# A change to a kernel

A Trainium2 kernel in raw Bass. Each change is traced through the code before it is run; then its result is given, and at the end why.

## The inputs

From the reference program:

~~~python
kernel_name = 'mk_gnn_resnorm_d4_gnn_r32_f0f7fb'
~~~

The reference program's inputs, by name, type and shape:

~~~text
x: float32 [3125, 64]
src: int32 [103125]
dst: int32 [103125]
edge_attr_3: float32 [103125, 3]
edge_attr_32: float32 [103125, 32]
edge_attr_64: float32 [103125, 64]
edge_weight: float32 [103125]
L0_gnn_w_proj: float32 [4, 64, 64]
L0_gnn_radial_score: float32 [4, 64]
L0_gnn_tangential_score: float32 [4, 64]
L0_gnn_radial_distance_scale: float32 []
L0_gnn_w_out: float32 [64, 64]
L1_gnn_w_l: float32 [3, 64, 64]
L1_gnn_b_l: float32 [3, 64]
L1_gnn_w_r: float32 [3, 64, 64]
L1_gnn_gamma: float32 [3, 64]
L1_gnn_beta: float32 [3, 64]
L1_gnn_w_res: float32 [64, 64]
L1_gnn_b_res: float32 [64]
L1_gnn_w_fc: float32 [64, 64]
L1_gnn_b_fc: float32 [64]
L2_gnn_WQ: float32 [64, 64]
L2_gnn_bQ: float32 [64]
L2_gnn_WK: float32 [64, 64]
L2_gnn_bK: float32 [64]
L2_gnn_WV: float32 [64, 64]
L2_gnn_bV: float32 [64]
L2_gnn_WO: float32 [64, 64]
L2_gnn_bO: float32 [64]
L2_gnn_We1: float32 [32, 32]
L2_gnn_be1: float32 [32]
L2_gnn_We2: float32 [32, 8]
L2_gnn_be2: float32 [8]
~~~

## The kernel

This version passes the check below. Parts that the changes do not touch are left out, as marked.

~~~python
import concourse.bass as bass
from concourse import mybir
from contextlib import ExitStack, contextmanager
F32 = mybir.dt.float32
BF16 = mybir.dt.bfloat16
F16 = mybir.dt.float16
I32 = mybir.dt.int32
ALU = mybir.AluOpType
ACT = mybir.ActivationFunctionType
AX = mybir.AxisListType.X
RMAX = bass.bass_isa.ReduceOp.max
P = 128
N, E, F = 3125, 103125, 64
NW = 25
NP = NW * P
FULLW, RESTW = N // P, N % P
H0, H2, DK = 4, 8, 8
# ... lines 18 to 20 left out
TAN = PAIR + 1
ED = 32
U = 5
TILES = -(-E // P)
TAIL0 = TILES * P - E
G = 3
TURN = 2 * G
TT = TILES + TURN
CH = -(-TT // P)
HW = 2 * NW
Q, QN = 4, 16
# ... lines 32 to 34 left out
TURN_BIT, TILE_BIT = 15, 10
# ... lines 36 to 42 left out
BANK = 512
class Phase:
# ... lines 45 to 50 left out
        done = self.ctx.__exit__(*a)
# ... lines 52 to 55 left out
    def sb(self, name, shape, dt=F32):
        return self.ctx.enter_context(self.nc.sbuf_tensor(f"{self.name}_{name}", shape, dt))
    def ps(self, name, shape, dt=F32):
        return self.ctx.enter_context(self.nc.psum_tensor(f"{self.name}_{name}", shape, dt))
    def sem(self, name):
        self.sems.append(self.nc.alloc_semaphore(f"{self.name}_{name}"))
        return self.sems[-1]
class Borrowed(Phase):
    def __init__(self, nc, name, flat, start=0):
        super().__init__(nc, name)
        self.flat, self.at = flat, start
    def sb(self, name, shape, dt=F32):
# ... lines 68 to 82 left out
    def __init__(self, eng, sem, base=0):
        self.eng, self.sem, self.n, self.base = eng, sem, 0, base
# ... lines 85 to 91 left out
_IDENT = {}
def node_linear(nc, ph, tag, src, weights, fin, fout, bias, dst, scale=None):
# ... lines 94 to 103 left out
            def _(pool):
                with pool.Fori(0, NW // U) as i:
                    pool.wait_ge(s_turned_ps, i + 1)
                    pool.tensor_copy(staged[:, :, :], src[:, bass.ds(i * U, U), 0:fin]).then_inc(s_staged, 1)
# ... lines 108 to 123 left out
            def _(act):
                act.sem_inc(s_turned, 1)
                act.sem_inc(s_out_ps, 1)
                with act.Fori(0, NW // U) as i:
                    act.wait_ge(s_turned_ps, i + 2)
                    act.wait_ge(s_out_ps, i + 1)
                    act.copy(turned[0:fin, :, :], turned_ps[0:fin, 0:U, :]).then_inc(s_turned, 1)
# ... lines 131 to 159 left out
def by_node(rows):
    return rows.rearrange("(w p) f -> p w f", p=P)
def build(nc, a, out):
    with Phase(nc, "all") as whole:
        sb, sem = whole.sb, whole.sem
# ... lines 165 to 168 left out
        table_q = dram("table_q", [NP, F])
# ... lines 170 to 181 left out
        flat = counts[:, :, :].rearrange("p b d -> p (b d)")
# ... lines 183 to 187 left out
        most = sb("most", [P, H0 * H2])
        def in_range(v, lo, hi, why):
            return nc.s_assert_within(v, lo, hi, skip_runtime_bounds_check_because=why)
        def least(eng, v, top):
            r = eng.alloc_register()
            eng.reg_alu(r, eng.to_reg(v), top, ALU.min)
            return in_range(eng.snap(r), 0, top, "the smaller of two")
        def is_less(eng, a, b):
            r = eng.alloc_register()
            eng.reg_alu(r, eng.to_reg(a), eng.to_reg(b), ALU.is_lt)
            return in_range(eng.snap(r), 0, 1, "a comparison")
        def at_once(eng, *values):
            for v in values:
                eng.to_reg(v)
# ... lines 202 to 207 left out
        def loop_windows(eng, body, before=None, after=None, again=None):
# ... lines 209 to 227 left out
                def _(sp):
                    if there:
                        sp.dma_start(spilled, flat).then_inc(s, 16)
                    else:
                        sp.dma_start(flat, spilled).then_inc(s, 16)
                    sp.wait_ge(s, 16)
            nc.all_engine_barrier()
        def node_iota(ph):
            iota = ph.sb("iota", [P, P])
# ... lines 237 to 240 left out
                def _(pool):
                    pool.iota(iota[:, :], [[1, P]], base=0, channel_multiplier=0,
                              allow_small_or_imprecise_dtypes=True).then_inc(s, 1)
                    pool.iota(starts[:, :], [[P, NW]], base=0, channel_multiplier=0,
                              allow_small_or_imprecise_dtypes=True).then_inc(s, 1)
                    pool.wait_ge(s, 2)
# ... lines 247 to 253 left out
                def _(sp):
                    sp.dma_start(src_i[:, :], src_kept).then_inc(s, 16)
                    sp.dma_start(dst_f[:, :], dst_kept).then_inc(s, 16)
                    sp.wait_ge(s, 32)
# ... lines 258 to 265 left out
            into = ph.sb(tag + "into", [P, P])
# ... lines 267 to 332 left out
            into = ph.sb(tag + "into", [P, P])
# ... lines 334 to 341 left out
                def match(dve, w, t, s, n):
                    dve.tensor_scalar(rel[:, :], dst_f[:, bass.ds(t, 1)],
                                      starts[:, bass.ds(w, 1)], None, ALU.subtract).then_inc(s, 1)
                    dve.wait_ge(s, n)
                    dve.tensor_scalar(into[:, :], iota[:, :], rel[:, 0:1], None, ALU.is_equal).then_inc(s, 1)
                    dve.wait_ge(s, n + 1)
# ... lines 348 to 385 left out
        with Phase(nc, "first") as first:
            src_i = first.sb("src_i", [P, TT], I32)
            dst_f = first.sb("dst_f", [P, TT])
# ... lines 389 to 572 left out
                        def _(act):
                            act.wait_ge(s_turned, 1)
                            act.copy(src_i[:, :], turn_ps[:, 0, 0:TT]).then_inc(s_copied, 1)
                            act.copy(dst_f[:, :], turn_ps[:, 1, 0:TT]).then_inc(s_copied, 1)
                            act.copy(lens[:, :], turn_ps[:, 2, 0:TT]).then_inc(s_copied, 1)
# ... lines 578 to 585 left out
                spread = ph.sb("spread", [P, A0 + 1])
# ... lines 587 to 589 left out
                s_ld, s_ch, s_less, s_exp, s_rows = (ph.sem(n) for n in ("s_ld", "s_ch", "s_less", "s_exp", "s_rows"))
# ... lines 591 to 624 left out
                    def _(pool):
                        pool.wait_ge(s_top, 1)
                        pool.partition_all_reduce(top_all[:, :, :].rearrange("p a n -> p (a n)"),
                                                  top[:, :, :].rearrange("p a n -> p (a n)"), P, RMAX).then_inc(s_all, 1)
# ... lines 629 to 651 left out
                    def _(act):
                        act.wait_ge(s_less, 2)
                        act.activation(factor_r[:, :, :], logits[:, :, 0:H0], ACT.Exp).then_inc(s_exp, 1)
                        act.activation(factor_t[:, :, :], logits[:, :, H0:A0], ACT.Exp).then_inc(s_exp, 1)
                        act.activation(weight[:, :], lens[:, :], ACT.Exp).then_inc(s_exp, 1)
            with Phase(nc, "edges0") as ph:
# ... lines 658 to 660 left out
                nodes = ph.sb("nodes", [P, P])
# ... lines 662 to 689 left out
                s_seen_dve, s_most_all = ph.sem("s_seen_dve"), ph.sem("s_most_all")
# ... lines 691 to 723 left out
                with nc.Block() as block:
# ... lines 725 to 857 left out
                    def _(act):
# ... lines 859 to 880 left out
                        with act.Fori(0, NW) as w:
                            for side in range(2):
                                hw = act.snap(2 * w + side)
                                cum, end = turn_range(act, bass.ds(hw, 1))
# ... lines 885 to 909 left out
        with Phase(nc, "heads") as first:
            mean = first.sb("mean", [P, NW, F])
            w_out = first.sb("w_out", [F, F])
            with Phase(nc, "heads0") as ph:
# ... lines 914 to 929 left out
                    ph.sem(n) for n in ("s_ld", "s_ch", "s_cast", "s_rest", "s_zero", "s_x"))
# ... lines 931 to 945 left out
                    def _(pool):
                        pool.memset(minus_half[:, :], -0.5)
                        pool.tensor_copy(ident16[:, :], ident[:, :])
                    @block.vector
                    def _(dve):
                        dve.memset(x[:, NW - 1, :], 0.0).then_inc(s_zero, 1)
                        dve.memset(msg[:, :, :], 0.0).then_inc(s_zero, 1)
                        dve.memset(msg_t[:, :], 0.0).then_inc(s_zero, 1)
                        dve.wait_ge(s_ld, 80)
                for k in range(2):
# ... lines 956 to 958 left out
                    s_part, s_cast, s_seen = ph.sem(f"s_part{k}"), ph.sem(f"s_cast{k}"), ph.sem(f"s_seen{k}")
                    s_rads = (s_rad, s_rad2)
                    with nc.Block() as block:
# ... lines 962 to 1042 left out
                        def _(pe):
# ... lines 1044 to 1048 left out
                            def turn(w):
                                pe.wait_ge(s_msg, w + 1)
                                if w:
                                    pe.wait_ge(s_turned_sb, w)
                                nc.tensor.transpose(msg_ps[:, :], msg[:, w % 2, :], ident[:, :]).then_inc(s_turned, 1)
                            for w in range(NW):
                                if w >= U:
                                    pe.wait_ge(s_tan, w - U + 1)
                                for c in range(NW):
                                    if w == 0 and c % U == 0:
                                        pe.wait_ge(s_cast, 3 * (c // U) + 3)
                                    last = nc.tensor.matmul(tan_ps[:, w % U, 0:3 * TAN], counts[:, c, w * P:(w + 1) * P],
# ... lines 1061 to 1072 left out
                    def _(pool):
                        pool.wait_ge(s_deg, 1)
                        pool.partition_all_reduce(deg_top[:, 1:2], deg_top[:, 0:1], P, RMAX).then_inc(s_deg_all, 1)
# ... lines 1076 to 1084 left out
            def exact_first_layer():
                with Borrowed(nc, "exact0", flat) as ph:
                    counts_to_dram(ph, True)
                    tables, iotas = edge_tables(ph), node_iota(ph)
                    src_i, dst_f = tables
# ... lines 1090 to 1098 left out
                    s_ld, s_idx, s_seen, s_rows, s_used, s_ch, s_neg, s_zero = (
                        ph.sem(n) for n in ("s_ld", "s_idx", "s_seen", "s_rows", "s_used", "s_ch", "s_neg", "s_zero"))
                    s_exp, s_ch2, s_ch3 = ph.sem("s_exp"), ph.sem("s_ch2"), ph.sem("s_ch3")
                    with nc.Block() as block:
                        @block.sync
                        def _(sp):
                            sp.wait_ge(s_zero, 1)
                            with nc.allow_non_contiguous_dma("single edges"):
# ... lines 1107 to 1109 left out
                                sp.dma_start(lens[:, TILES - 1:TILES],
                                             a["edge_weight"][E - P:E].rearrange("(p t) -> p t", t=1)).then_inc(s_ld, 16)
# ... lines 1112 to 1116 left out
                        def _(pool):
                            pool.sem_inc(s_used, 1)
                            with pool.Fori(0, TILES) as t:
                                pool.wait_ge(s_used, t + 1)
                                pool.sem_inc(s_seen, 1)
                                pool.tensor_copy(idx[:, :], src_i[:, bass.ds(t, 1)]).then_inc(s_idx, 1)
                                pool.wait_ge(s_idx, t + 1)
                                pool.sem_inc(s_seen, 1)
# ... lines 1125 to 1127 left out
                        def _(dve):
# ... lines 1129 to 1136 left out
                            with dve.Fori(0, TILES) as t:
                                dve.wait_ge(s_rows, 16 * (t + 1))
                                of = score[:, bass.ds(t, 1), :].squeeze(1)
                                dve.tensor_tensor(of, of, row[:, :], ALU.add).then_inc(s_used, 1)
# ... lines 1141 to 1143 left out
                        def _(dve):
                            dve.tensor_scalar(score[:, :, :], score[:, :, :], 0.0, None, ALU.min).then_inc(s_neg, 1)
                        @block.scalar
                        def _(act):
                            act.wait_ge(s_neg, 1)
                            act.activation(score[:, :, :], score[:, :, :], ACT.Exp).then_inc(s_exp, 1)
# ... lines 1150 to 1173 left out
                        def _(dve):
                            dve.tensor_tensor(mean[:, :, :], mean[:, :, :], part_mean[:, :, :], ALU.add).then_inc(s_ch3, 1)
                            dve.wait_ge(s_ch3, 1)
# ... lines 1177 to 1190 left out
                    def _(dve):
                        step = Chain(dve, s_ch2)
                        step(dve.tensor_tensor(tmp[:, :, :], mean[:, :, :], mean[:, :, :], ALU.is_equal))
                        step(dve.memset(y[:, :, :], 0.0))
                        step(dve.copy_predicated(y[:, :, :], tmp[:, :, :].bitcast(I32), mean[:, :, :]))
                        step(dve.tensor_scalar(mean[:, :, :], y[:, :, :], 3.4028234e38, -3.4028234e38, ALU.min, ALU.max))
# ... lines 1197 to 1200 left out
                    def _(pool):
                        norm.on_gpsimd(pool)
                    @block.vector
                    def _(dve):
                        step = Chain(dve, s_ch3)
                        step(dve.scalar_tensor_tensor(y[:, :, :], x[:, :, :], 2.0, y[:, :, :], ALU.mult, ALU.add))
                        norm.on_vector(step, dve, y[:, :, :], x[:, :, :], tmp[:, :, :])
        def dense_sum(tag, parts, dst):
            with Phase(nc, tag) as ph:
                sum_ps = ph.ps("sum_ps", [P, U, BANK])
                s_sum, s_out = ph.sem("s_sum"), ph.sem("s_out")
                with nc.Block() as block:
                    @block.tensor
                    def _(pe):
                        for w in range(NW):
                            if w >= U:
                                pe.wait_ge(s_out, w - U + 1)
                            for c in range(NW):
                                last = nc.tensor.matmul(sum_ps[:, w % U, 0:3 * F], counts[:, c, w * P:(w + 1) * P],
                                                        parts[:, c, :, :].rearrange("p k f -> p (k f)"),
                                                        start=(c == 0), stop=(c == NW - 1))
                            last.then_inc(s_sum, 1)
                    @block.vector
                    def _(dve):
                        for w in range(NW):
                            dve.wait_ge(s_sum, w + 1)
                            dve.tensor_reduce(dst[:, w, 0:F], sum_ps[:, w % U, 0:3 * F].rearrange("p (k f) -> p f k", k=3),
                                              AX, ALU.add).then_inc(s_out, 1)
        def sum_by_edge(tag, h, dst):
            with nc.If(nc.values_load(flags[0:1, 1:2], min_val=0, max_val=1) > 0):
                nc.all_engine_barrier()
                with Borrowed(nc, tag, flat) as ph:
                    tables, iotas = edge_tables(ph), node_iota(ph)
                    s_st = ph.sem("s_st")
                    with nc.Block() as block:
                        @block.sync
                        def _(sp):
                            with nc.allow_non_contiguous_dma("table rows"):
                                sp.dma_start(by_node(table_h), h).then_inc(s_st, 16)
                            sp.wait_ge(s_st, 16)
                    nc.all_engine_barrier()
                    edge_sums(ph, tag + "_sums", table_h, None, dst, tables, iotas)
                nc.all_engine_barrier()
            nc.end_ifs()
            nc.all_engine_barrier()
        def split3(step, dve, parts, rest, src):
            step(dve.tensor_copy(parts[:, :, 0, :], src))
# ... lines 1248 to 1251 left out
        with Phase(nc, "rounds") as ph:
# ... lines 1253 to 1260 left out
            s_ld = ph.sem("s_ld")
            with nc.Block() as block:
                @block.scalar
                def _(act):
# ... lines 1265 to 1269 left out
                    for n, name in enumerate(("L1_gnn_b_l", "L1_gnn_gamma", "L1_gnn_beta")):
# ... lines 1271 to 1284 left out
            for r in range(3):
# ... lines 1286 to 1290 left out
                    def _(dve):
                        step = Chain(dve, s_ch)
                        step(dve.tensor_tensor(cat[:, :, 0:F], cat[:, :, 0:F], over(inv_deg[:, :], F), ALU.mult))
# ... lines 1294 to 1296 left out
                with nc.Block() as block:
                    @block.gpsimd
                    def _(pool):
                        norm.on_gpsimd(pool)
# ... lines 1301 to 1314 left out
                with nc.Block() as block:
                    @block.vector
                    def _(dve):
                        step = Chain(dve, s_ch)
                        step(dve.tensor_tensor(h_in, y[:, :, :], residual, ALU.add))
                        if r < 2:
                            split3(step, dve, parts, y[:, :, :], h_in)
# ... lines 1322 to 1324 left out
            with nc.Block() as block:
                @block.gpsimd
                def _(pool):
                    norm.on_gpsimd(pool)
                @block.vector
                def _(dve):
                    step = Chain(dve, s_ch)
# ... lines 1332 to 1338 stand in the diff
            lift = layer.sb("lift", [P, H2])
            with Phase(nc, "kvq") as ph:
                kv = ph.sb("kv", [P, NW, 2 * F])
# ... lines 1342 to 1349 left out
                with nc.Block() as block:
                    @block.sync
                    def _(sp):
                        sp.dma_start(b2[:, :], a["L2_gnn_be2"].partition_broadcast(P)).then_inc(s_w, 16)
                        for n, name in enumerate("QKVO"):
                            sp.dma_start(w_sq[:, n, :], a["L2_gnn_W" + name]).then_inc(s_w, 16)
                            sp.dma_start(b_sq[:, n, :], a["L2_gnn_b" + name].partition_broadcast(P)).then_inc(s_w, 16)
                        sp.wait_ge(s_w, 144)
                node_linear(nc, None, "q", x, w_sq[:, 0, :], F, F, b_sq[:, 0, :], q)
                node_linear(nc, None, "kv", x, w_sq[:, 1:3, :].rearrange("p a f -> p (a f)"), F, 2 * F,
                            b_sq[:, 1:3, :].rearrange("p a f -> p (a f)"), kv)
                s_st, s_ch, s_top, s_all, s_half = (ph.sem(n) for n in ("s_st", "s_ch", "s_top", "s_all", "s_half"))
                s_bound, s_root = ph.sem("s_bound"), ph.sem("s_root")
                with nc.Block() as block:
                    @block.sync
                    def _(sp):
                        with nc.allow_non_contiguous_dma("table rows"):
                            sp.dma_start(by_node(table_kv), kv[:, :, :]).then_inc(s_st, 16)
                        sp.wait_ge(s_st, 16)
# ... lines 1369 to 1374 left out
                        pool.wait_ge(s_bound, 1)
                        pool.tensor_tensor(bound[:, :], bound[:, :], half[:, :], ALU.pow).then_inc(s_root, 1)
# ... lines 1377 to 1384 stand in the diff
                        dve.tensor_reduce(top[:, 2 * H2:3 * H2], most[:, :].rearrange("p (j h) -> p h j", h=H2), AX,
                                          ALU.max).then_inc(s_top, 1)
# ... lines 1387 to 1392 left out
            def attend(tag, clamped):
                with Phase(nc, tag) as ph:
                    src_i = ph.sb("src_i", [P, TT], I32)
# ... lines 1396 to 1401 stand in the diff
                    into = ph.sb("into", [P, 2, G, P])
                    ahead = ph.sb("ahead", [P, 2, G, P], BF16)
                    into_t = ph.sb("into_t", [P, 2, G, P])
                    prod = ph.sb("prod", [P, 2, G, H2 * (DK + 1)])
                    score = ph.sb("score", [P, 2, G * H2])
                    values = ph.sb("values", [P, 2, G, 2 * F + H2])
                    sums = ph.sb("sums", [P, F])
# ... lines 1409 to 1416 stand in the diff
                    s_seen_dve = ph.sem("s_seen_dve")
                    s_rows = [ph.sem(f"s_rows{g}") for g in range(4)]
                    s_eas = [ph.sem(f"s_ea{h}") for h in range(2)]
                    s_biases = [ph.sem(f"s_bias{g}") for g in range(4)]
                    SC = 2 if clamped else 1
                    def of_window(eng, w):
                        hw, why = eng.snap(2 * w), "pairs of turns"
                        cum, _ = turn_range(eng, bass.ds(hw, 1))
                        _, end = turn_range(eng, bass.ds(hw + 1, 1))
                        return (in_range(eng.snap(cum >> 1), 0, NW * TILES, why), in_range(eng.snap(end >> 1), 1, NW * TILES, why), hw)
# ... lines 1427 to 1433 stand in the diff
                                for g in range(4):
                                    pool.wait_ge(s_idx, 4 * i + g + 1)
                                    pool.wait_ge(s_m, 4 * i + g + 1)
                                    pool.sem_inc(s_seen, 1)
# ... lines 1438 to 1442 left out
                        def _(sp):
                            sp.dma_start(src_i[:, :], src_kept).then_inc(s_ld, 16)
                            sp.dma_start(dst_f[:, :], dst_kept).then_inc(s_ld, 16)
                            with sp.Fori(0, NW) as w:
                                cum, end, hw = of_window(sp, w)
                                rlo = sp.snap(load_word(sp, 2, bass.ds(hw, 1)) >> TILE_BIT)
                                with sp.Fori(cum, end) as v:
                                    for g in range(4):
# ... lines 1451 to 1456 stand in the diff
                                        with nc.allow_non_contiguous_dma("rows"):
                                            sp.dma_start(bias[:, g], bias_kept[bass.ds(first_row, G * P), :].rearrange("(t p) h -> p t h", p=P)
# ... lines 1459 to 1466 stand in the diff
                        def _(dve):
# ... lines 1468 to 1489 stand in the diff
                                nine = prod[:, h].rearrange("p j (h d) -> p j h d", d=DK + 1)
                                dve.wait_ge(s_rows[g], 16 * G * (v + 1))
                                next_idx(base_next, g)
                                dve.wait_ge(s_q, k + 1)
                                dve.tensor_tensor(nine[:, :, :, 0:DK], mine.rearrange("p j (h d) -> p j h d", d=DK),
                                                  q_ps[:, h, 0:G * F].rearrange("p (j h d) -> p j h d", d=DK, h=H2), ALU.mult)
                                dve.wait_ge(s_biases[g], 16 * (v + 1))
                                dve.tensor_tensor(nine[:, :, :, DK], bias[:, g], lift[:, :].unsqueeze(1).broadcast_to([P, G, H2]),
                                                  ALU.add).then_inc(s_prod, 1)
# ... lines 1499 to 1503 left out
                            def weigh(v, g):
                                h, mine = g % 2, rows[:, g * G:(g + 1) * G, F:2 * F]
                                dve.wait_ge(s_exp, 4 * v + g + 1)
                                dve.tensor_tensor(values[:, h, :, 0:F].rearrange("p j (h d) -> p j h d", d=DK),
                                                  mine.rearrange("p j (h d) -> p j h d", d=DK),
                                                  values[:, h, :, F:F + H2].unsqueeze(3).broadcast_to([P, G, H2, DK]),
                                                  ALU.mult).then_inc(s_m, 1)
                            start_lo = in_range(dve.snap(load_word(dve, 2, slice(0, 1)) >> TILE_BIT), 0, TILES, "first tile")
# ... lines 1512 to 1539 stand in the diff
                            act.sem_inc(s_free, 1)
                            act.sem_inc(s_sum_st, 16)
# ... lines 1542 to 1560 stand in the diff
                                act.copy(sums[:, :], acc[:, F + H2:2 * F + H2]).then_inc(s_free, 1)
                                act.wait_ge(s_free, w + 2)
                                act.dma_start(edge_sum[bass.ds(w, 1)].squeeze(0), sums[:, :]).then_inc(s_sum_st, 16)
                            act.wait_ge(s_sum_st, 16 * NW + 16)
                        @block.tensor
# ... lines 1566 to 1594 stand in the diff
                                            last = nc.tensor.matmul(acc[:, 0:2 * F + H2], into[:, h, j, :], values[:, h, j, :],
                                                                    start=False, stop=True, skip_group_check=True)
                                        last.then_inc(s_half, 1)
            def exact_shift():
                with Borrowed(nc, "exact2", flat) as ph:
                    counts_to_dram(ph, True)
                    tables, iotas = edge_tables(ph), node_iota(ph)
                    src_i, dst_f = tables
# ... lines 1603 to 1609 left out
                    s_st, s_dst, s_idx, s_seen, s_k, s_q, s_used, s_steps, s_ld = (
                        ph.sem(n) for n in ("s_st", "s_dst", "s_idx", "s_seen", "s_k", "s_q", "s_used", "s_steps", "s_ld"))
                    with nc.Block() as block:
# ... lines 1613 to 1619 stand in the diff
                                                 ).then_inc(s_ld, 16)
                            sp.wait_ge(s_st, 16)
                            sp.wait_ge(s_ld, 64)
                        @block.gpsimd
                        def _(pool):
                            pool.sem_inc(s_used, 1)
                            pool.wait_ge(s_dst, 1)
                            pool.wait_ge(s_st, 16)
                            with pool.Fori(0, TILES) as t:
                                pool.wait_ge(s_used, t + 1)
                                pool.sem_inc(s_seen, 1)
                                pool.tensor_copy(idx[:, 0:1], src_i[:, bass.ds(t, 1)])
                                pool.tensor_copy(idx[:, 1:2], dst_in[:, bass.ds(t, 1)]).then_inc(s_idx, 1)
                                pool.wait_ge(s_idx, t + 1)
                                pool.sem_inc(s_seen, 1)
                                pool.indirect_dma_start(k_row[:, :], None, table_kv,
                                                        bass.IndirectOffsetOnAxis(ap=idx[:, 0:1], axis=0)).then_inc(s_k, 16)
                                pool.indirect_dma_start(q_row[:, :], None, table_q,
                                                        bass.IndirectOffsetOnAxis(ap=idx[:, 1:2], axis=0)).then_inc(s_q, 16)
                        @block.vector
                        def _(dve):
                            dve.tensor_scalar(dst_in[:, :], dst_f[:, :], 0.0, None, ALU.max).then_inc(s_dst, 1)
                            dve.wait_ge(s_ld, 64)
                            with dve.Fori(0, TILES) as t:
                                n = 2 * t
                                dve.wait_ge(s_k, 16 * (t + 1))
                                dve.wait_ge(s_q, 16 * (t + 1))
                                of = score[:, bass.ds(t, 1), :].squeeze(1)
                                dve.tensor_tensor(prod[:, :], k_row[:, 0:F], q_row[:, :], ALU.mult).then_inc(s_steps, 1)
                                dve.wait_ge(s_steps, n + 1)
                                dve.tensor_reduce(of, prod[:, :].rearrange("p (h d) -> p h d", d=DK), AX, ALU.add).then_inc(s_steps, 1)
                                dve.wait_ge(s_steps, n + 2)
                                dve.tensor_tensor(of, of, bias[:, bass.ds(t, 1), :].squeeze(1), ALU.add).then_inc(s_used, 1)
                    subtract_largest(ph, "largest2", score, bias, dst_f, iotas)
                    s_new, s_zero = ph.sem("s_new"), ph.sem("s_zero")
                    with nc.Block() as block:
                        @block.vector
                        def _(dve):
                            dve.memset(lift[:, :], 0.0).then_inc(s_zero, 1)
                        @block.sync
                        def _(sp):
                            with nc.allow_non_contiguous_dma("rows"):
                                for t0 in range(0, TT, TT // 4):
                                    sp.dma_start(bias_kept[BATCH + t0 * P:BATCH + (t0 + TT // 4) * P, :].rearrange("(t p) h -> p t h", p=P),
                                                 bias[:, t0:t0 + TT // 4, :]).then_inc(s_new, 16)
                            sp.wait_ge(s_new, 64)
# ... lines 1666 to 1674 left out
                    def _(pool):
                        pool.wait_ge(s_low, 1)
                        pool.partition_all_reduce(low[:, 1:2], low[:, 0:1], P, RMAX).then_inc(s_all, 1)
# ... lines 1678 to 1711 left out
                    def _(pool):
                        norm.on_gpsimd(pool)
                    @block.vector
                    def _(dve):
                        step = Chain(dve, s_ch2)
                        step(dve.tensor_tensor(y[:, :, :], y[:, :, :], x[:, :, :], ALU.add))
                        norm.on_vector(step, dve, y[:, :, :], x[:, :, :], tmp[:, :, :])
        with Phase(nc, "last") as ph:
# ... lines 1720 to 1726 left out
                def _(sp):
                    with nc.allow_non_contiguous_dma("rows"):
                        sp.dma_start(sums[:, :, :], edge_sum.rearrange("w p f -> p w f")).then_inc(s_ct, 16)
                    sp.wait_ge(s_ct, 16)
                @block.vector
                def _(dve):
                    step = Chain(dve, s_ch)
                    split3(step, dve, parts, y[:, :, :], x[:, :, :])
# ... lines 1735 to 1738 left out
            with nc.Block() as block:
                @block.gpsimd
                def _(pool):
                    norm.on_gpsimd(pool)
# ... lines 1743 to 1752 left out
                def _(sp):
                    sp.wait_ge(s_res, 1)
                    with nc.allow_non_contiguous_dma("rows"):
                        sp.dma_start(by_node(out[0:FULLW * P]), x[:, 0:FULLW, :]).then_inc(s_out, 16)
                        sp.dma_start(out[FULLW * P:N], x[0:RESTW, FULLW, :]).then_inc(s_out, 16)
                    sp.wait_ge(s_out, 32)
# ... lines 1759 to 1776 left out
~~~

## The check

Each version is built for the chip and then run in the instruction-level simulator with its race detector on. The run must end, and the outputs must be finite and agree with the reference within bounds. A version can fail by a data race, a semaphore race, a deadlock, NaN or inf, wrong values, a read of memory that it has not written, or a refusal by the build. The simulator fills memory that was never written with NaN and refuses most reads of bytes that still belong to an earlier tile.

## Change 1, to the kernel above

~~~diff
--- before.py
+++ after.py
@@ -1332,7 +1332,7 @@
                     step(dve.tensor_tensor(y[:, :, :], y[:, :, :], x[:, :, :], ALU.add))
                     norm.on_vector(step, dve, y[:, :, :], x[:, :, :], cat[:, :, 0:F])
         with Phase(nc, "attention") as layer:
-            q = layer.sb("q", [P, NW, F])
+            q = layer.sb("q", [P, NW + 1, F])
             attn = layer.sb("attn", [P, NW, F + H2])
             w_sq = layer.sb("w_sq", [F, 4, F])
             b_sq = layer.sb("b_sq", [P, 4, F])
@@ -1377,8 +1377,9 @@
                     @block.vector
                     def _(dve):
                         step = Chain(dve, s_ch)
-                        step(dve.tensor_scalar(q[:, :, :], q[:, :, :], float(DK) ** -0.5, None, ALU.mult))
-                        for n, of in enumerate((q[:, :, :], kv[:, :, 0:F])):
+                        step(dve.memset(q[:, NW, :], 0.0))
+                        step(dve.tensor_scalar(q[:, 0:NW, :], q[:, 0:NW, :], float(DK) ** -0.5, None, ALU.mult))
+                        for n, of in enumerate((q[:, 0:NW, :], kv[:, :, 0:F])):
                             step(dve.tensor_tensor(sq[:, :, :], of, of, ALU.mult))
                             step(dve.tensor_reduce(norms[:, :, :], sq[:, :, :].rearrange("p w (h d) -> p w h d", d=DK), AX, ALU.add))
                             step(dve.tensor_reduce(top[:, n * H2:(n + 1) * H2], norms[:, :, :].rearrange("p w h -> p h w"), AX, ALU.max))
@@ -1396,6 +1397,7 @@
                     dst_f = ph.sb("dst_f", [P, TT])
                     zeros = ph.sb("zeros", [P, 2 * F + H2])
                     nodes = ph.sb("nodes", [P, P])
+                    starts = ph.sb("starts", [P, NW + 1])
                     idx = ph.sb("idx", [P, 4 * G], I32)
                     rows = ph.sb("rows", [P, 4 * G, 2 * F])
                     bias = ph.sb("bias", [P, 4, G, H2])
@@ -1409,8 +1411,8 @@
                     t_ps = ph.ps("t_ps", [P, 2, 2 * BANK], BF16)
                     q_ps = ph.ps("q_ps", [P, 2, BANK])
                     acc = ph.ps("acc", [P, BANK])
-                    s_ld, s_init, s_nodes, s_idx, s_seen, s_ea = (
-                        ph.sem(n) for n in ("s_ld", "s_init", "s_nodes", "s_idx", "s_seen", "s_ea_go"))
+                    s_ld, s_init, s_idx, s_seen, s_ea = (
+                        ph.sem(n) for n in ("s_ld", "s_init", "s_idx", "s_seen", "s_ea_go"))
                     s_into, s_ahead, s_t, s_tc, s_q, s_prod, s_score, s_exp, s_m, s_half, s_free, s_sum_st = (
                         ph.sem(n) for n in ("s_into", "s_ahead", "s_turned_ps", "s_turned", "s_query", "s_prod", "s_score",
                                             "s_exp", "s_weighted", "s_half_done", "s_acc_free", "s_sums_stored"))
@@ -1427,7 +1429,9 @@
                     with nc.Block() as block:
                         @block.gpsimd
                         def _(pool):
-                            pool.iota(nodes[:, :], [[1, P]], base=-P, channel_multiplier=0,
+                            pool.iota(nodes[:, :], [[1, P]], base=0, channel_multiplier=0,
+                                      allow_small_or_imprecise_dtypes=True).then_inc(s_init, 1)
+                            pool.iota(starts[:, :], [[P, NW + 1]], base=0, channel_multiplier=0,
                                       allow_small_or_imprecise_dtypes=True).then_inc(s_init, 1)
                             pairs = in_range(load_word(pool, 0, slice(HW, HW + 1)), 1, NW * TILES, "half of all turns")
                             with pool.Fori(0, pairs) as i:
@@ -1451,6 +1455,8 @@
                                         if g % 2 == 0:
                                             base = least(sp, sp.snap(rlo + 2 * TURN * (v - cum) + g * G), TILES)
                                         h, tile = g % 2, base + (g % 2) * G
+                                        firsts = [least(sp, sp.snap((tile + j) * P), E - P) for j in range(G)]
+                                        at_once(sp, *firsts)
                                         sp.wait_ge(s_prod, 4 * v + g + 1)
                                         sp.sem_inc(s_ea, 1)
                                         first_row = in_range(sp.snap(tile * P + BATCH), 0, BATCH + (TT - G) * P, "rows of three tiles")
@@ -1459,8 +1465,7 @@
                                                          ).then_inc(s_biases[g], 16)
                                         sp.wait_ge(s_half, 4 * v + g + 1)
                                         sp.sem_inc(s_ea, 1)
-                                        for j in range(G):
-                                            e0 = least(sp, sp.snap((tile + j) * P), E - P)
+                                        for j, e0 in enumerate(firsts):
                                             sp.dma_start(values[:, h, j, F + H2:2 * F + H2],
                                                          a["edge_attr_64"][bass.ds(e0, P), :]).then_inc(s_eas[h], 16)
                         @block.vector
@@ -1468,22 +1473,23 @@
                             dve.memset(zeros[:, :], 0.0).then_inc(s_init, 1)
                             dve.sem_inc(s_m, 4)
                             dve.sem_inc(s_prod, 4)
-                            dve.sem_inc(s_into, 1)
                             dve.wait_ge(s_ld, 32)
-                            dve.wait_ge(s_init, 2)
+                            dve.wait_ge(s_init, 3)
                             def next_idx(base, g):
                                 dve.tensor_copy(idx[:, g * G:(g + 1) * G], src_i[:, bass.ds(base + (g % 2) * G, G)]).then_inc(s_idx, 1)
-                            def match(base, v, g):
+                            def match_ahead(w, base, v, g):
                                 h, k = g % 2, 4 * v + g
                                 dve.wait_ge(s_t, k + 1)
                                 for j in range(G):
-                                    last = dve.tensor_scalar(ahead[:, h, j, :], nodes[:, :], dst_f[:, bass.ds(base + h * G + j, 1)],
-                                                             None, ALU.is_equal)
+                                    last = dve.tensor_scalar(ahead[:, h, j, :], nodes[:, :], starts[:, bass.ds(w, 1)],
+                                                             dst_f[:, bass.ds(base + h * G + j, 1)], ALU.add, ALU.is_equal)
                                 last.then_inc(s_ahead, 1)
+                            def match_into(w, base, v, g):
+                                h, k = g % 2, 4 * v + g
                                 dve.wait_ge(s_half, k + 1)
                                 for j in range(G):
-                                    last = dve.tensor_scalar(into[:, h, j, :], nodes[:, :], dst_f[:, bass.ds(base + h * G + j, 1)],
-                                                             None, ALU.is_equal)
+                                    last = dve.tensor_scalar(into[:, h, j, :], nodes[:, :], starts[:, bass.ds(w, 1)],
+                                                             dst_f[:, bass.ds(base + h * G + j, 1)], ALU.add, ALU.is_equal)
                                 last.then_inc(s_into, 1)
                             def scores(base_next, v, g):
                                 h, k, mine = g % 2, 4 * v + g, rows[:, g * G:(g + 1) * G, 0:F]
@@ -1512,28 +1518,31 @@
                             start_on = least(dve, dve.snap(start_lo + TURN), TILES)
                             for g in range(4):
                                 next_idx(start_on if g > 1 else start_lo, g)
+                            for g in range(2):
+                                match_ahead(0, start_lo, 0, g)
+                            match_into(0, start_lo, 0, 0)
                             with dve.Fori(0, NW) as w:
                                 cum, end, hw = of_window(dve, w)
                                 rlo = dve.snap(load_word(dve, 2, bass.ds(hw, 1)) >> TILE_BIT)
                                 rlo_next = dve.snap(load_word(dve, 2, bass.ds(hw + 2, 1)) >> TILE_BIT)
-                                dve.wait_ge(s_into, 4 * cum + 1)
-                                dve.sem_inc(s_seen_dve, 1)
-                                dve.tensor_scalar(nodes[:, :], nodes[:, :], float(P), None, ALU.add).then_inc(s_nodes, 1)
-                                dve.wait_ge(s_nodes, w + 1)
-                                dve.sem_inc(s_seen_dve, 1)
                                 with dve.Fori(cum, end) as v:
                                     done = dve.snap(rlo + 2 * TURN * (v - cum))
                                     bases = [least(dve, done, TILES), least(dve, dve.snap(done + TURN), TILES)]
-                                    left = in_range(dve.snap(end - v - 2 + (1 << TURN_BIT)), 0, 1 << (TURN_BIT + 1), "turns left")
-                                    ended = in_range(dve.snap(1 - ((left >> TURN_BIT) & 1)), 0, 1, "one bit")
-                                    on = dve.snap(done + 2 * TURN)
-                                    on = dve.snap(on + ended * (rlo_next - on))
+                                    going = is_less(dve, v + 1, end)
+                                    w_next = in_range(dve.snap(w + 1 - going), 0, NW, "one past the last at most")
+                                    on = in_range(dve.snap(rlo_next + going * (done + 2 * TURN - rlo_next)), 0, 1 << 16, "tiles")
                                     nexts = [least(dve, on, TILES), least(dve, dve.snap(on + TURN), TILES)]
-                                    match(bases[0], v, 0)
+                                    at_once(dve, *bases, w_next, *nexts)
                                     for g in range(4):
+                                        if g < 2:
+                                            match_ahead(w, bases[1], v, g + 2)
+                                        else:
+                                            match_ahead(w_next, nexts[0], v + 1, g - 2)
                                         scores(nexts[g // 2], v, g)
                                         if g < 3:
-                                            match(bases[(g + 1) // 2], v, g + 1)
+                                            match_into(w, bases[(g + 1) // 2], v, g + 1)
+                                        else:
+                                            match_into(w_next, nexts[0], v + 1, 0)
                                         weigh(v, g)
                         @block.scalar
                         def _(act):
@@ -1542,19 +1551,20 @@
                             act.preload_act_table(ACT.Exp)
                             def copy_turned(v, g):
                                 act.wait_ge(s_t, 4 * v + g + 3)
+                                act.wait_ge(s_q, 4 * v + g + 1)
                                 act.copy(into_t[:, g % 2], t_ps[:, g % 2, 0:G * P].rearrange("p (j n) -> p j n", n=P)).then_inc(s_tc, 1)
+                            copy_turned(0, 0)
+                            copy_turned(0, 1)
                             with act.Fori(0, NW) as w:
                                 cum, end, hw = of_window(act, w)
                                 with act.Fori(cum, end) as v:
-                                    copy_turned(v, 0)
                                     for g in range(4):
                                         k = 4 * v + g
+                                        copy_turned(v + (g + 2) // 4, (g + 2) % 4)
                                         act.wait_ge(s_score, SC * k + SC)
                                         act.wait_ge(s_half, k + 1)
                                         act.activation(values[:, g % 2, :, F:F + H2], score[:, g % 2].rearrange("p (j h) -> p j h", h=H2),
                                                        ACT.Exp).then_inc(s_exp, 1)
-                                        if g < 3:
-                                            copy_turned(v, g + 1)
                                 act.wait_ge(s_half, 4 * end + 2)
                                 act.copy(attn[:, bass.ds(w, 1), :].squeeze(1), acc[:, 0:F + H2])
                                 act.wait_ge(s_sum_st, 16 * w + 16)
@@ -1566,29 +1576,36 @@
                         def _(pe):
                             pe.sem_inc(s_half, 2)
                             pe.sem_inc(s_t, 2)
-                            pe.wait_ge(s_init, 2)
-                            def spread(w, v, g):
+                            pe.wait_ge(s_init, 3)
+                            def turn(v, g):
                                 h, k = g % 2, 4 * v + g
                                 pe.wait_ge(s_ahead, k + 1)
                                 for j in range(G):
                                     last = nc.tensor.transpose(t_ps[:, h, j * P:(j + 1) * P], ahead[:, h, j, :], ident16[:, :])
                                 last.then_inc(s_t, 1)
+                            def query(w, v, g):
+                                h, k = g % 2, 4 * v + g
                                 pe.wait_ge(s_tc, k + 1)
                                 for j in range(G):
                                     last = nc.tensor.matmul(q_ps[:, h, j * F:(j + 1) * F], into_t[:, h, j, :],
                                                             q[:, bass.ds(w, 1), :].squeeze(1), start=True, stop=True)
                                 last.then_inc(s_q, 1)
+                            turn(0, 0)
+                            turn(0, 1)
+                            query(0, 0, 0)
                             with pe.Fori(0, NW) as w:
                                 cum, end, hw = of_window(pe, w)
                                 pe.wait_ge(s_free, w + 1)
                                 nc.tensor.matmul(acc[:, 0:2 * F + H2], zeros[:, 0:P], zeros[:, :], start=True, stop=True)
                                 with pe.Fori(cum, end) as v:
-                                    spread(w, v, 0)
+                                    w_next = in_range(pe.snap(w + 1 - is_less(pe, v + 1, end)), 0, NW, "one past the last at most")
+                                    at_once(pe, w_next)
                                     for g in range(4):
-                                        if g < 3:
-                                            spread(w, v, g + 1)
+                                        pe.wait_ge(s_tc, 4 * v + g + 1)
+                                        turn(v + (g + 2) // 4, (g + 2) % 4)
+                                        query(w if g < 3 else w_next, v + (g + 1) // 4, (g + 1) % 4)
                                         h, k = g % 2, 4 * v + g
-                                        pe.wait_ge(s_into, k + 2)
+                                        pe.wait_ge(s_into, k + 1)
                                         pe.wait_ge(s_eas[h], 16 * G * (2 * v + g // 2 + 1))
                                         pe.wait_ge(s_m, k + 5)
                                         for j in range(G):
@@ -1613,7 +1630,7 @@
                         @block.sync
                         def _(sp):
                             with nc.allow_non_contiguous_dma("table rows"):
-                                sp.dma_start(by_node(table_q), q[:, :, :]).then_inc(s_st, 16)
+                                sp.dma_start(by_node(table_q), q[:, 0:NW, :]).then_inc(s_st, 16)
                                 for t0 in range(0, TT, TT // 4):
                                     sp.dma_start(bias[:, t0:t0 + TT // 4, :],
                                                  bias_kept[BATCH + t0 * P:BATCH + (t0 + TT // 4) * P, :].rearrange("(t p) h -> p t h", p=P)
~~~

### Trace

1. Hunks in order.
 - `q` grows from `[P, NW, F]` to `[P, NW + 1, F]`.
 - kvq vector block: a memset of `q[:, NW, :]` is added, and scaling and norms are restricted to `0:NW`.
 - New `starts` `[P, NW + 1]` F32 in attend.
 - `s_nodes` is dropped from the semaphores.
 - Pool: `nodes` iota base goes from -P to 0, a second iota fills `starts`, both increment `s_init`.
 - SP: three edge offsets `firsts` are computed before the waits.
 - DVE: the initial `s_into` increment is removed, `s_init` wait becomes 3, `match` splits into `match_ahead` and `match_into`, the node advance block disappears, a prologue is added, and `w_next` and `going` appear.
 - ACT: `copy_turned` gains a wait on `s_q`, runs two turns ahead, and has a prologue of two copies.
 - PE: `spread` splits into `turn` and `query`, with a prologue and a wait on `s_tc`; the `s_into` wait becomes k + 1.
 - exact_shift: the DMA of `q` is sliced to `0:NW`.

2. `q` row NW. It is read by `query(w_next, ...)` when w_next = 25, at the end of window 24. Its writer is `step(dve.memset(q[:, NW, :], 0.0))` in the "kvq" phase, before attend. Size grows by 64 × 4 = 256 B per partition, and `starts` by 26 × 4 = 104 B. These are small. `node_linear(..., q)` now gets a destination with 26 windows; its lines that write `dst` are left out, so that use is not settled here. The visible part loops `NW // U` times, 5 windows each, covering 0 to 24.

3. The new iotas. `s_init` increments are nodes, starts and `zeros` memset: 3. DVE and PE wait for 3. With base 0, nodes + starts[w] equals the values 128w to 128w + 127, which match the old nodes after w + 1 additions of 128 from base -128. At w = 25 the values start at 3200, inside the 26 columns of `starts`. The dual-scalar `tensor_scalar` takes two [P, 1] pointer operands, `starts` and `dst_f`, both F32; the Trainium skill requires two pointer scalars to share a dtype, and they do. The removed `s_nodes` waits belonged to the in-place update, which is gone too.

4. `s_into`. Before, one seed increment, and PE waited k + 2; now no seed and k + 1. For k = 0 the prologue `match_into(0, start_lo, 0, 0)` supplies 1. It waits `s_half` ≥ 1, and PE seeds `s_half` with 2. The count agrees.

5. `match_ahead` against `turn`. `ahead` has two halves. Turns 0 and 1 wait `s_t` ≥ 1 and ≥ 2, met by the seed `pe.sem_inc(s_t, 2)`. Turn 2 waits `s_t` ≥ 3, the seed plus transpose 0, so half 0 has been read. PE's `turn(0, 0)` waits `s_ahead` ≥ 1, supplied by the DVE prologue. This pair runs: after PE's `turn(0, 0)` and `turn(0, 1)`, `s_t` = 4.

6. `copy_turned(0, 0)` on ACT, in the prologue. The lines are
 `act.wait_ge(s_t, 4 * v + g + 3)`
 `act.wait_ge(s_q, 4 * v + g + 1)`
 then the copy with `.then_inc(s_tc, 1)`.
 The first wait needs `s_t` ≥ 3 and is met once transpose 0 is done. The second needs `s_q` ≥ 1. Where does the first increment of `s_q` come from?

7. The tuple binds `s_q` to "s_query". The only printed increment is `last.then_inc(s_q, 1)` at the end of `query`. The first call on PE is `query(0, 0, 0)`, which begins with `pe.wait_ge(s_tc, k + 1)`, that is `s_tc` ≥ 1. The only printed increment of `s_tc` is the copy in `copy_turned`, and the first of these is `copy_turned(0, 0)`. So ACT waits for PE's query 0, and PE's query 0 waits for ACT's copy 0.

8. Could a seed break the cycle? The preambles stand printed. ACT: `act.sem_inc(s_free, 1)`, `act.sem_inc(s_sum_st, 16)`, then the table preload. PE: `pe.sem_inc(s_half, 2)` and `pe.sem_inc(s_t, 2)`. DVE: `s_m` by 4 and `s_prod` by 4. SP's printed increments are on `s_ea` inside its loop, and Pool's before its loop are only the two iotas. None touches `s_q` or `s_tc`. The left-out lines 1438 to 1442 and 1499 to 1503 sit inside Pool's loop and inside `scores`. A seed there would not help: DVE's `scores(…, 0, 0)` itself waits `dve.wait_ge(s_q, k + 1)` with k = 0 before multiplying from `q_ps`. That wait also shows the convention: `s_q` ≥ k + 1 means query k is complete, so a seed of 2 would leave `q_ps` read too early.

9. Could the wait be meant for an older query? The half `into_t[:, h]` was last read by query k − 2, so reuse needs `s_q` ≥ k − 1. The written threshold is two higher than that. A middle trip shows the same: in the loop at v = 3, g = 1, `copy_turned(3, 3)` has turn number 15 and waits `s_q` ≥ 16, query 15, which waits `s_tc` ≥ 16, the very copy being held. The mismatch is thus on every trip, and the first is the prologue.

10. What else is held at that point? PE sits in `query(0, 0, 0)` before its window loop. DVE passes its two `match_ahead` calls and `match_into`, enters window 0, and `match_ahead(0, bases[1], 0, 2)` passes on `s_t` ≥ 3. `scores` then stops at `s_q` ≥ 1. SP and Pool go on only until their `s_prod`, `s_half` and `s_m` waits exceed the seeds. No engine can raise `s_q` or `s_tc`.

11. The remaining PE ordering, had the waits cleared: turn k + 2 writes `t_ps` half h after `pe.wait_ge(s_tc, 4 * v + g + 1)`, that is copy k read. That agrees. `q_ps` half h is overwritten by query k + 1, whose earlier user is `scores` of k − 1. PE orders this through its wait `s_m` ≥ k + 5 − 1 at the previous trip (s_m seed 4, so k − 1 weighed), which implies that product was done. It closes.

12. The SP change: `firsts` uses `least(sp, ..., E - P)`, the same bound as before, merely earlier; the DMA still follows the `s_half` wait. Register pressure from the extra held values cannot be counted from the printed lines.

13. Weighing. The cycle ACT copy 0 → PE query 0 → ACT copy 0 is certain on every schedule, with no dependence on data. The unseen `dst` lines of `node_linear` and register counts are only possible build refusals. The forecast is a hang at the start of the attention phase.

Verdict before the run: it deadlocks (chance of passing: 3 in 100).

### Result

The version deadlocked.

~~~text
DeadlockException: Deadlock detected!
simulate(): machine quiescent with 19 timeline(s) still parked — deadlock:
  Core 0: PE waits for ACT, ACT waits for PE.
  The program has branches, so an instruction said to be still to come may never run.
  Core 0: PE is stuck at I-11754 (Matmult, kernel.py:1590): edges2_s_turned (Sem108) is 0 and must be >= 1. ACT I-11603 (TensorCopy, kernel.py:1555) would add 1, but ACT is stuck at it; 5 more instructions would add to it.
  Core 0: ACT is stuck at I-11603 (TensorCopy, kernel.py:1555): edges2_s_query (Sem109) is 0 and must be >= 1. PE I-11756 (Matmult, kernel.py:1590) would add 1, but comes 2 instructions after I-11754, where PE is stuck; 4 more instructions would add to it.
  Core 0: PL is stuck at I-10821 (EventSemaphore, just before kernel.py:1444): edges2_s_weighted (Sem113) is 4 and must be >= 5. DVE I-11457 (TensorTensor, kernel.py:1513) would add 1, but comes 12 instructions after I-11423, where DVE is
~~~

## Trying a fix

Steps 6 to 9 found this fault. The message matches: PE I-11754 waits for `edges2_s_turned` at 1, ACT I-11603 for `edges2_s_query` at 1. Removing the added `s_q` wait suffices: `turn(k)` follows `query(k - 2)` on PE, so the `s_t` wait protects `into_t`.

~~~diff
--- before.py
+++ after.py
@@ -1552,5 +1552,4 @@
                             def copy_turned(v, g):
                                 act.wait_ge(s_t, 4 * v + g + 3)
-                                act.wait_ge(s_q, 4 * v + g + 1)
                                 act.copy(into_t[:, g % 2], t_ps[:, g % 2, 0:G * P].rearrange("p (j n) -> p j n", n=P)).then_inc(s_tc, 1)
                             copy_turned(0, 0)
~~~

Copies 0 and 1 now need only transposes 0 and 1, which releases query 0. In the loop, `turn(k + 2)` comes after `query(k)`, and MATMULs complete in order, so copy k + 2 cannot overwrite `into_t` early. The turn's `s_tc` wait keeps `t_ps` safe. No space or register is added. The remaining risk is a later race or wrong value hidden by the early hang; the traced counts make that small. Chance of passing: 91 in 100.

The patched version passed the check.

The run confirms that removing the `s_q` wait ends the deadlock, and that no race or wrong value was hidden behind it; the patched version was not run on a chip. The patch cures the fault: PE's order and the `s_t` wait still protect `into_t`, and all other lines of the change stay. Another place to mend is PE's preamble, with a seed of 2 on `s_q` and `scores` waiting for k + 3.

## Why change 1 failed

The deciding rule comes from the code: two waits that each need an increment behind the other cannot be met in any order. Before the change, `spread` put query k − 1 ahead of the transposes of turn k on PE, and the Trainium skill's TensorE page says that MATMULs complete in program order. The `s_t` wait alone therefore protected `into_t`. A chip would hang as well (not run).

The trace in hindsight. The forecast of a deadlock was right. Steps 6 and 7 decided it by following `s_q` and `s_tc` to each other's producers, and step 9 found the excess: k + 1 where k − 1 is enough. The patched version shows that even k − 1 need not be waited for, since PE issues turn k after query k − 2.

Step 8 is false in "A seed there would not help": a seed of 2 breaks the cycle between ACT and PE, and `q_ps` is then read too early only if the wait in `scores` stays at k + 1; it would have to become k + 3. Also false there is "SP's printed increments are on `s_ea` inside its loop": SP's DMAs also raise `s_ld` before the loop, and `s_biases` and `s_eas` inside it. None of these is `s_q` or `s_tc`, so the finding stands.

Step 2's doubt about `node_linear` and step 12's about registers rested on left-out lines. The simulator ran, so neither was a build refusal, and the patched version leaves both unchanged.

To carry over. When a software-pipelining change adds a buffer-reuse wait to a producer, check first whether a wait already there, with the other engine's program order, covers the reuse. If the new wait stays, its first trips must pass before any reader has run, through a seed, a threshold of zero, or no wait on those trips, and its threshold must name the earlier reader of that buffer half and not the consumer of the value being produced. If a seed is added, every other wait that counts the real increments of that semaphore must move by the same amount.
